# A change to a kernel

A Trainium2 kernel in raw Bass. Each change is traced through the code before it is run; then its result is given, and at the end why.

## The inputs

From the reference program:

~~~python
kernel_name = 'mk_adaln_d2_jaxref_r4_6d753e'
~~~

The reference program's inputs, by name, type and shape:

~~~text
L0_attn_X: float32 [2, 2048, 256]
L0_attn_W_q: float32 [256, 256]
L0_attn_W_k: float32 [256, 256]
L0_attn_W_v: float32 [256, 256]
L0_attn_W_o: float32 [256, 256]
L0_ffn_gate_w: float32 [8, 256]
L0_ffn_expert_w: float32 [8, 256, 256]
L0_c: float32 [2, 256]
L0_wmod: float32 [256, 1536]
L1_attn_key: float32 [512, 4, 256]
L1_attn_value: float32 [512, 4, 256]
L1_attn_u_w: float32 [512, 256]
L1_attn_u_b: float32 [512]
L1_attn_v_w: float32 [512, 256]
L1_attn_v_b: float32 [512]
L1_attn_o_w: float32 [256, 512]
L1_attn_o_b: float32 [256]
L1_attn_pos: float32 [8, 511]
L1_attn_zero: float32 [8, 1]
L1_attn_neg: float32 [8, 511]
L1_ffn_ln_w: float32 [256]
L1_ffn_Wg: float32 [256, 8]
L1_ffn_bg: float32 [8]
L1_ffn_W1a: float32 [8, 256, 1024]
L1_ffn_b1a: float32 [8, 1024]
L1_ffn_W1b: float32 [8, 256, 1024]
L1_ffn_b1b: float32 [8, 1024]
L1_ffn_W2: float32 [8, 1024, 256]
L1_ffn_b2: float32 [8, 256]
L1_c: float32 [2, 256]
L1_wmod: float32 [256, 1536]
~~~

## The kernel

This version passes the check below. Parts that the changes do not touch are left out, as marked.

~~~python
from contextlib import ExitStack
import numpy as np
import concourse.bass as bass
from concourse import mybir
F32 = mybir.dt.float32
BF16 = mybir.dt.bfloat16
I32 = mybir.dt.int32
U32 = mybir.dt.uint32
F32R = mybir.dt.float32r
ACT = mybir.ActivationFunctionType
ALU = mybir.AluOpType
AX = mybir.AxisListType
B, T, D = 2, 2048, 256
NTOK = B * T
P = 128
KT = D // P
CH = 512
TPC = CH // P
NCH = NTOK // CH
CPS = T // CH
NT = NTOK // P
H0, DH = 16, 16
HG = 4
NS = B * H0 // HG
JT = T // P
VW = 32
SPLIT = 3
Q_PARTS = (0, 0, 1, 1, 0, 2)
K_PARTS = (0, 1, 0, 1, 2, 0)
QROWS = DH * len(Q_PARTS)
# ... lines 31 to 52 left out
class Count:
    def __init__(self, engine, sem, start=0):
        self.engine, self.sem, self.start, self.n = engine, sem, start, 0
# ... lines 56 to 58 left out
    def wait(self):
        self.engine.wait_ge(self.sem, self.start + self.n)
# ... lines 61 to 63 left out
def first(i):
    return isinstance(i, int) and i == 0
def at(i, step, n):
    return slice(i * step, i * step + n) if isinstance(i, int) else bass.ds(i * step, n)
# ... lines 68 to 75 left out
    def sem(self, name):
        taken = self.nc.alloc_semaphore(name)
        Mem.of_stage.append(taken)
        return taken
SA, CA, GA, SB_, CB, GB = range(6)
def modulation(nc, a, k):
    with ExitStack() as stack:
# ... lines 83 to 90 left out
        loaded = k.constants_loaded
        c_ready, cb_ready, ones_set = m.sem("silu_c_ready"), m.sem("cb_ready"), m.sem("mod_ones_set")
        product, copied, own = m.sem("mod_product"), m.sem("mod_copied"), m.sem("mod_own")
        x_loaded = [m.sem(f"x_loaded{b}") for b in range(B)]
        LOADS = 6
        with nc.Block() as block:
# ... lines 97 to 102 left out
            def _(sp):
                sp.dma_start(cT[:, 0, :, :], a["cT0"]).then_inc(loaded, 16)
                sp.dma_start(cT[:, 1, :, :], a["cT1"]).then_inc(loaded, 16)
                for layer, name in enumerate(("wmod0", "wmod1")):
                    sp.dma_start(wm[:, layer, :, :], a[name].rearrange("(k p) n -> p k n", p=P)).then_inc(loaded, 16)
                sp.dma_start(k.ident[:, :], a["ident"]).then_inc(loaded, 16)
                sp.dma_start(masks[:, :], a["masks"]).then_inc(loaded, 16)
                sp.wait_ge(loaded, 16 * LOADS)
            @block.scalar
            def _(act):
                act.wait_ge(loaded, 16 * LOADS)
# ... lines 114 to 140 left out
            def _(dve):
                nc.vector.memset(ones[:, :], 1.0).then_inc(ones_set, 1)
                dve.wait_ge(ones_set, 1)
# ... lines 144 to 154 left out
                dve.wait_ge(loaded, 16 * LOADS)
                own_n = Count(dve, own)
# ... lines 157 to 162 left out
def guard_gates(nc, k, own, sign, mag):
    for mods in k.mods:
        for which in (GA, GB):
            gate = mods[:, :, which, :]
            own.wait()
            own.add(nc.vector.tensor_scalar(sign, gate, 0.0, 2.0, ALU.is_ge, ALU.mult))
            own.step(nc.vector.scalar_tensor_tensor(out=mag, in0=gate, scalar=-1.0, in1=gate,
                                                    op0=ALU.mult, op1=ALU.max))
            own.step(nc.vector.tensor_scalar(mag, mag, 0.25, None, ALU.max))
            own.step(nc.vector.scalar_tensor_tensor(out=gate, in0=sign, scalar=-1.0, in1=mag,
# ... lines 173 to 175 left out
def aggregate(nc, own, k):
    (mean_e, m2_e), (mean_o, m2_o) = ((k.stats[:, :, i], k.stats[:, :, i + 1]) for i in (1, 4))
    own.add(nc.vector.tensor_tensor(k.mean[:, :], mean_e, mean_o, ALU.add))
    own.add(nc.vector.tensor_tensor(k.spread[:, :], mean_e, mean_o, ALU.subtract))
    own.step(nc.vector.tensor_tensor(k.ve[:, :], m2_e, m2_o, ALU.add))
    own.add(nc.vector.tensor_scalar(k.mean[:, :], k.mean[:, :], 0.5, None, ALU.mult))
    own.add(nc.vector.tensor_scalar(k.ve[:, :], k.ve[:, :], 1.0 / D, EPS, ALU.mult, ALU.add))
    own.step(nc.vector.scalar_tensor_tensor(out=k.spread[:, :], in0=k.spread[:, :], scalar=0.25, in1=k.spread[:, :],
                                            op0=ALU.mult, op1=ALU.mult))
    assert own.n == AGGREGATE_STEPS
    return nc.vector.tensor_tensor(k.ve[:, :], k.ve[:, :], k.spread[:, :], ALU.add)
def row_stats(nc, k, i):
    for u in range(TPC):
        t = at(i * TPC + u, 1, 1)
        nc.vector.bn_stats(out=k.stats[:, t, :].rearrange("p o s -> p (o s)"),
                           in_=k.x[:, t, :].rearrange("p o d -> p (o d)"))
def root(nc, pool, k, norm):
    if norm == 0:
        nc.gpsimd.memset(k.neghalf[:, :], -0.5).then_inc(k.power_set, 1)
        pool.wait_ge(k.power_set, 1)
    pool.wait_ge(k.ve_ready, norm + 1)
    nc.gpsimd.tensor_tensor(k.rstd[:, :], k.ve[:, :], k.neghalf[:, :], ALU.pow).then_inc(k.rstd_ready, 1)
def normalize(nc, k, own, i, h, scale, shift, done):
    for u in range(TPC):
        own.add(nc.vector.tensor_scalar(h[:, u, :], k.x[:, at(i * TPC + u, 1, 1), :].rearrange("p o d -> p (o d)"),
                                        k.mean[:, at(i * TPC + u, 1, 1)], k.rstd[:, at(i * TPC + u, 1, 1)],
                                        ALU.subtract, ALU.mult))
# ... lines 203 to 210 stand in the diff
def load_values(engine, k, s, va, loaded):
    engine.dma_start(va, k.v_scr[s, :, :, :]).then_inc(loaded, 16)
def projections(nc, a, k):
    with ExitStack() as stack:
        m = Mem(nc, stack)
        raw = m.sb("wqkv_raw", [P, KT, 5 * D])
        w = m.sb("wqkv", [P, 2, KT, 5 * D], F32R)
        trig = m.sb("trig", [P, 2, T])
        h = m.sb("h", [P, TPC, D])
        hT = m.sb("hT", [P, 2, 2, KT, CH], F32R)
        rot = m.sb("rot", [P, 2, 2, KT, CH])
        rem = m.sb("rem", [P, 2, KT, CH])
        parts = m.sb("parts", [P, 2, SPLIT, KT, CH], BF16)
        va = raw[:, :, :].rearrange("p k n -> p (k n)")[:, 0:TPC * H0 * VW].rearrange("p (u h w) -> p u h w", u=TPC, h=H0)
        p_t = m.ps("p_t", [P, KT, CH])
        p_qk = m.ps("p_qk", [P, 2, KT, CH])
        p_v = m.ps("p_v", [P, TPC, D])
        w_loaded, trig_loaded = m.sem("w_loaded"), m.sem("trig_loaded")
        w_high, w_ready = m.sem("a_w_high"), m.sem("a_w_ready")
        h_ready, turned, hT_high, hT_ready = m.sem("a_h_ready"), m.sem("a_turned"), m.sem("a_hT_high"), m.sem("a_hT_ready")
        qk_psum, v_psum = m.sem("a_qk_psum"), m.sem("a_v_psum")
        qk_taken, rot_ready = m.sem("a_qk_taken"), m.sem("a_rot_ready")
        rounded, rem_ready, last_part = m.sem("a_rounded"), m.sem("a_rem_ready"), m.sem("a_last_part")
        va_ready, va_stored = m.sem("a_va_ready"), m.sem("a_va_stored")
        parts_stored = [m.sem(f"a_parts_stored{qk}") for qk in range(2)]
        own, ones_set = m.sem("a_own"), m.sem("a_ones_set")
        NHG = H0 // HG
        columns = [slice(0, 2 * D), slice(2 * D, 4 * D), slice(4 * D, 5 * D)]
        def all_chunks(engine, chunk):
            chunk(0, 0)
            chunk(1, 1)
            with engine.Fori(1, NCH // 2 - 1) as i:
                chunk(2 * i, 0)
                chunk(2 * i + 1, 1)
            chunk(NCH - 2, 0)
            chunk(NCH - 1, 1)
        def last_chunk(i):
            return isinstance(i, int) and i == NCH - 1
        with nc.Block() as block:
            @block.sync
            def _(sp):
                def store(i):
                    b = i // CPS
                    c = i % CPS
                    sp.wait_ge(va_ready, i + 1)
                    for hg in range(NHG):
                        sp.dma_start(
                            k.v_scr[at(b * NHG + hg, 1, 1), :, at(c, TPC, TPC), :].rearrange("s p u n -> (s p) u n"),
                            va[:, :, HG * hg:HG * hg + HG, :].rearrange("p u h n -> p u (h n)")).then_inc(va_stored, 16)
                    for qk in range(2):
                        sp.wait_ge(last_part, 2 * i + qk + 1)
                        for part in range(SPLIT):
                            sp.dma_start(
                                k.qk_scr[qk, part][at(b, D, D), at(c, CH, CH)].rearrange("(k p) t -> p k t", p=P),
                                parts[:, qk, part, :, :]).then_inc(parts_stored[qk], 16)
                sp.dma_start(raw[:, :, :], a["wqkv"].rearrange("(k p) n -> p k n", p=P)).then_inc(w_loaded, 16)
                sp.dma_start(trig[:, :, :], a["trig"]).then_inc(trig_loaded, 16)
                with sp.Fori(0, NCH) as i:
                    store(i)
                for qk in range(2):
                    sp.wait_ge(parts_stored[qk], 16 * SPLIT * NCH)
                sp.wait_ge(va_stored, 16 * NHG * NCH)
            @block.gpsimd
            def _(pool):
                def add(i, qk):
                    pool.wait_ge(qk_taken, 4 * i + 2 * qk + 2)
                    if not first(i):
                        pool.wait_ge(last_part, 2 * i + qk - 1)
                    nc.gpsimd.tensor_tensor(rem[:, qk, :, :], rot[:, qk, 0, :, :], rot[:, qk, 1, :, :],
                                            ALU.add).then_inc(rot_ready, 1)
                def split_off(i, qk):
                    pool.wait_ge(rounded, 4 * i + 2 * qk + 2)
                    nc.gpsimd.tensor_tensor(parts[:, qk, 2, :, :], rem[:, qk, :, :], parts[:, qk, 1, :, :],
                                            ALU.subtract).then_inc(last_part, 1)
                def chunk(i, par):
                    for qk in range(2):
# ... lines 287 to 292 stand in the diff
                                            ).then_inc(w_ready, 1)
                all_chunks(pool, chunk)
            @block.vector
            def _(dve):
                def norm(i):
                    c = Count(dve, own, AGGREGATE_STEPS + NORM_STEPS * i)
                    if not first(i):
                        dve.wait_ge(turned, i)
                    normalize(nc, k, c, i, h[:, :, :], k.mod(0, i // CPS, CA), k.mod(0, i // CPS, SA), h_ready)
                    assert c.n == NORM_STEPS
                def rest_of_hT(i, par):
                    dve.wait_ge(hT_high, i + 1)
                    nc.vector.tensor_tensor(hT[:, par, LO, :, :], p_t[:, :, :], hT[:, par, HI, :, :],
                                            ALU.subtract).then_inc(hT_ready, 1)
                def rotate(i, qk):
                    for s in range(2):
                        dve.wait_ge(qk_psum, 4 * i + 2 * qk + s + 1)
                        table = trig[:, s, at(i % CPS, CH, CH)]
                        nc.vector.tensor_tensor(rot[:, qk, s, :, :], p_qk[:, s, :, :],
                                                table.unsqueeze(1).to_broadcast([P, KT, CH]),
                                                ALU.mult).then_inc(qk_taken, 1)
                def split(i, qk):
                    dve.wait_ge(rounded, 4 * i + 2 * qk + 1)
                    nc.vector.tensor_tensor(rem[:, qk, :, :], rem[:, qk, :, :], parts[:, qk, 0, :, :],
                                            ALU.subtract).then_inc(rem_ready, 1)
                def chunk(i, par):
                    if not last_chunk(i):
                        norm(i + 1)
                    if first(i):
                        dve.wait_ge(trig_loaded, 16)
                    else:
                        split(i - 1, 1)
                    rotate(i, 0)
                    if not last_chunk(i):
                        rest_of_hT(i + 1, 1 - par)
                    split(i, 0)
                    rotate(i, 1)
                aggregate(nc, Count(dve, own), k).then_inc(k.ve_ready, 1)
                dve.wait_ge(k.rstd_ready, 1)
# ... lines 332 to 334 left out
                nc.vector.memset(va[:, :, :, :], 1.0).then_inc(ones_set, 1)
                all_chunks(dve, chunk)
                split(NCH - 1, 1)
            @block.scalar
            def _(act):
                def round_hT(i, par):
                    act.wait_ge(turned, i + 1)
                    nc.scalar.activation(hT[:, par, HI, :, :], p_t[:, :, :], ACT.Copy).then_inc(hT_high, 1)
                def take_v(i):
                    act.wait_ge(v_psum, i + 1)
                    if first(i):
                        act.wait_ge(ones_set, 1)
                    else:
                        act.wait_ge(va_stored, 16 * NHG * i)
                    nc.scalar.activation(va[:, :, :, 0:DH], p_v[:, :, :].rearrange("p u (h d) -> p u h d", d=DH),
                                         ACT.Copy).then_inc(va_ready, 1)
                def split(i, qk):
                    act.wait_ge(rot_ready, 2 * i + qk + 1)
                    if not first(i):
                        act.wait_ge(parts_stored[qk], 16 * SPLIT * i)
# ... lines 355 to 379 stand in the diff
                    pe.wait_ge(h_ready, i + 1)
                    if not first(i):
                        pe.wait_ge(hT_ready, i)
                    for kt in range(KT):
                        for u in range(TPC):
                            last = nc.tensor.transpose(p_t[:, kt, u * P:(u + 1) * P], h[:, u, kt * P:(kt + 1) * P],
                                                       k.ident[:, :])
                    last.then_inc(turned, 1)
                def product(i, par, qk):
                    for s in range(2):
                        if not (first(i) and qk == 0):
                            pe.wait_ge(qk_taken, 4 * i + 2 * qk + s - 1)
                        for mb in range(KT):
                            for kt in range(KT):
                                col = (2 * qk + s) * D + mb * P
                                for wp, hp in PRODUCTS:
                                    last = nc.tensor.matmul(p_qk[:, s, mb, :], w[:, wp, kt, col:col + P], hT[:, par, hp, kt, :],
                                                            start=(kt, wp, hp) == (0, HI, HI),
                                                            stop=(kt, wp, hp) == (KT - 1, LO, HI))
                        last.then_inc(qk_psum, 1)
                def chunk(i, par):
                    pe.wait_ge(hT_ready, i + 1)
                    if first(i):
                        pe.wait_ge(w_ready, 3)
                    product(i, par, 0)
                    if not first(i):
                        pe.wait_ge(va_ready, i)
                    for u in range(TPC):
                        for kt in range(KT):
                            for wp, hp in PRODUCTS:
                                last = nc.tensor.matmul(p_v[:, u, :], hT[:, par, hp, kt, u * P:(u + 1) * P],
                                                        w[:, wp, kt, 4 * D:5 * D],
                                                        start=(kt, wp, hp) == (0, HI, HI),
                                                        stop=(kt, wp, hp) == (KT - 1, LO, HI))
                    last.then_inc(v_psum, 1)
                    if not last_chunk(i):
                        turn(i + 1)
                    product(i, par, 1)
                turn(0)
                all_chunks(pe, chunk)
UNITS = sum(TPC * (c + 1) for c in range(CPS))
NBUF = 3
def attention(nc, a, k):
    with ExitStack() as stack:
        m = Mem(nc, stack)
        NPROBS, NSCORES = 3, 3
        qa_rest = m.sb("qa", [P, NBUF - 1, HG, T], BF16)
        ka_rest = m.sb("ka", [P, NBUF - 1, HG, T], BF16)
        va_rest = m.sb("va3", [P, NBUF - 1, JT, HG * VW])
        qa = [k.qa0] + [qa_rest[:, n, :, :] for n in range(NBUF - 1)]
        ka = [k.ka0] + [ka_rest[:, n, :, :] for n in range(NBUF - 1)]
        va = [k.va0] + [va_rest[:, n, :, :] for n in range(NBUF - 1)]
# ... lines 432 to 435 left out
        max_parts = m.sb("max_parts", [P, TPC, SPLIT, HG], BF16)
        max_rows = m.sb("max_rows", [SPLIT * HG, 2, CH], BF16)
# ... lines 438 to 442 left out
        stage_loaded = [m.sem(f"stage_loaded{n}") for n in range(NBUF)]
        scores_ready, probs_ready, probs_used = m.sem("scores_ready"), m.sem("probs_ready"), m.sem("probs_used")
        diag_masked = m.sem("diag_masked")
# ... lines 446 to 449 left out
        ones_set, own, recip_ready = m.sem("ones_set"), m.sem("b_own"), m.sem("recip_ready")
        IDLE = (NS - 1 + 1) % NBUF
        sign, mag = (qa[IDLE][:, n, 0:2 * B * D].bitcast(F32).rearrange("p (b d) -> p b d", b=B) for n in range(2))
        gates_own = m.sem("b_gates_own")
        LOADS = 2 * len(Q_PARTS) + 1
# ... lines 455 to 460 left out
        diag_no = {}
        for n, (c, j) in enumerate(units):
            if j >= TPC * c:
                diag_no[n] = len(diag_no)
        DIAGS = len(diag_no)
# ... lines 466 to 474 left out
        assert (NS - 2) % NBUF == 0
# ... lines 476 to 478 left out
        def all_stages(engine, stage):
            stage(0, 0, True, 1)
            with engine.Fori(0, (NS - 2) // NBUF) as turn:
                for n in range(1, NBUF + 1):
                    stage(NBUF * turn + n, n % NBUF, True, turn + (n + 1) // NBUF + ((n + 1) % NBUF > 0))
            stage(NS - 1, (NS - 1) % NBUF, False, 0)
# ... lines 485 to 492 left out
        def output_at(s, n):
            c, j = units[n]
            if j != AFTER_TURN_O or not c and first(s):
# ... lines 496 to 498 left out
        for n, (c, j) in enumerate(units):
            M_ORDER += [("max", u) for pair in range(2) for u in maxima_of(n, pair, True)]
            S_ORDER += [("exp", HG * n + h) for h in range(HG)]
            if n in TURN_MAXIMA:
                S_ORDER.append(("rows", CPS * TURN_MAXIMA[n][1] + TURN_MAXIMA[n][0]))
            if j == AFTER_TURN_O:
                M_ORDER.append(("out", c - 1))
        M_AT, S_AT = {x: i for i, x in enumerate(M_ORDER)}, {x: i for i, x in enumerate(S_ORDER)}
# ... lines 507 to 512 left out
        def wait_m_bank(pe, s, x, more):
            i = M_AT[x] - 2
            if i < 0:
                what, which = M_ORDER[i]
                which -= NMAX if what == "max" else CPS
                if first(s):
# ... lines 519 to 521 left out
            if first(s) and (what, which) == ("out", -1):
# ... lines 523 to 531 left out
        def wait_s_bank(pe, s, x, more):
            i = S_AT[x] - NSCORES
            if i < 0 and first(s):
# ... lines 535 to 537 left out
            if not more and S_ORDER[i][0] == "rows" and S_ORDER[i][1] >= CPS:
                i -= NSCORES
            what, which = S_ORDER[i]
            if what == "rows":
                pe.wait_ge(max_rows_ready, CPS * (s if i >= 0 else s - 1) + which + 1)
            else:
                pe.wait_ge(probs_ready, HG * UNITS * s + which + 1 - (0 if i >= 0 else HG * UNITS))
        with nc.Block() as block:
            @block.gpsimd
            def _(pool):
                def load(s):
                    if s >= NBUF:
                        pool.wait_ge(probs_used, UNITS * (s - NBUF + 1))
                    load_scores_rows(pool, k, s, qa[s % NBUF], ka[s % NBUF], stage_loaded[s % NBUF])
                    load_values(pool, k, s, va[s % NBUF][:, :, :], stage_loaded[s % NBUF])
                def mask(s, n):
                    c, j = units[n]
                    lo = (j - TPC * c) * P
                    for h in range(HG):
                        pool.wait_ge(probs_ready, HG * (UNITS * s + n) + h + 1)
                        block_ = probs[:, (UNITS * s + n) % NPROBS, h, lo:lo + P]
                        last = nc.gpsimd.affine_select(block_, block_, pattern=[[1, P]], compare_op=ALU.is_ge, fill=0.0, base=0,
                                                       channel_multiplier=-1)
# ... lines 561 to 574 stand in the diff
                    n = CPS * s + c
                    sp.wait_ge(max_rows_ready, n + 1)
                    sp.dma_start(k.max_scr[c % 2], max_rows[:, c % 2, :]).then_inc(max_stored, 16)
                    sp.wait_ge(max_stored, 16 * n + 16)
                    if not first(n):
                        sp.wait_ge(max_placed, 16 * n)
                    sp.dma_start(qa[buf][QROWS:QROWS + SPLIT, :, c * CH:(c + 1) * CH],
                                 k.max_scr[c % 2].rearrange("(o h) t -> o h t", o=SPLIT)).then_inc(max_placed, 16)
                def stage(s, buf, more, loads):
                    for n in range(UNITS):
                        turned = maxima_turned_at(s, n, more)
                        if turned:
                            place(turned[0], (buf + TURN_MAXIMA[n][1]) % NBUF, turned[1])
                for c in range(2):
                    place(0, 0, c)
                all_stages(sp, stage)
            @block.tensor
            def _(pe):
                def maximum(s, buf, u, at_bank):
                    c, i, bank, hp = max_units[u]
                    width = CH if bank < c else P * (i + 1)
                    for hh in range(2):
                        hd = 2 * hp + hh
                        q0 = (c * TPC + i) * P
                        last = nc.tensor.matmul(p_m[:, at_bank, hh, 0:width], qa[buf][0:QROWS, hd, q0:q0 + P],
                                                ka[buf][0:QROWS, hd, bank * CH:bank * CH + width],
# ... lines 601 to 605 left out
                def scores(s, buf, n, h, more):
# ... lines 607 to 610 left out
                    nc.tensor.matmul(p_s[:, s_bank(x, buf), lo:CH], ka[buf][0:QROWS + SPLIT, h, j * P:(j + 1) * P],
                                     qa[buf][0:QROWS + SPLIT, h, c * CH + lo:(c + 1) * CH],
                                     start=True, stop=True).then_inc(scores_ready, 1)
                def values(s, buf, n):
                    c, j = units[n]
                    lo = max(0, j - TPC * c) * P
                    if n in diag_no:
                        pe.wait_ge(diag_masked, DIAGS * s + diag_no[n] + 1)
                    else:
                        pe.wait_ge(probs_ready, HG * (UNITS * s + n) + HG)
                    if j == 0 and (c or not first(s)):
                        pe.wait_ge(o_taken, CPS * s + c)
                    for h in range(HG):
                        last = nc.tensor.matmul(p_o[VW * h:VW * (h + 1), lo:CH], va[buf][:, j, VW * h:VW * (h + 1)],
                                                probs[:, (buf * UNITS + n) % NPROBS, h, lo:CH], start=j == 0, stop=j == TPC * (c + 1) - 1)
                    last.then_inc(probs_used, 1)
                def turn_maxima(n, at_bank):
                    pe.wait_ge(max_parts_ready, n + 1)
                    rows = p_s[:, at_bank, :].bitcast(BF16)
                    for i in range(TPC):
                        last = nc.tensor.transpose(rows[0:SPLIT * HG, i * P:(i + 1) * P],
                                                   max_parts[:, i, :, :].rearrange("p s h -> p (s h)"), k.identb[:, :])
                    last.then_inc(max_turned, 1)
                def turn_outputs(s, c, at_bank):
                    pe.wait_ge(o_taken, CPS * s + c + 1)
                    for u in range(TPC):
                        last = nc.tensor.transpose(p_m[:, at_bank, 0, u * P:(u + 1) * P], o_sb[:, u * P:(u + 1) * P],
                                                   k.ident[:, :])
                    last.then_inc(o_turned, 1)
                def stage(s, buf, more, loads):
                    nbuf = (buf + 1) % NBUF
# ... lines 642 to 647 stand in the diff
                            if pair:
                                if n:
                                    values(s, buf, n - 1)
                                elif not first(s):
                                    values(s - 1, (buf - 1) % NBUF, UNITS - 1)
                            for u in maxima_of(n, pair, more):
                                if u == NMAX:
                                    pe.wait_ge(stage_loaded[nbuf], 16 * LOADS * loads)
                                wait_m_bank(pe, s, ("max", u), more)
                                if u < NMAX:
                                    maximum(s, buf, u, m_bank(("max", u)))
                                else:
                                    maximum(s + 1, nbuf, u - NMAX, m_bank(("max", u)))
                        turned = maxima_turned_at(s, n, more)
                        if turned:
                            x = ("rows", CPS * TURN_MAXIMA[n][1] + TURN_MAXIMA[n][0])
                            wait_s_bank(pe, s, x, more)
                            turn_maxima(CPS * turned[0] + turned[1], s_bank(x, buf))
                        out = output_at(s, n)
                        if out:
                            x = ("out", c - 1)
                            wait_m_bank(pe, s, x, more)
                            turn_outputs(*out, m_bank(x))
                pe.wait_ge(k.stage0_loaded, 16 * LOADS)
                for u in range(2 * MAX_LEAD):
                    if u >= 2:
                        pe.wait_ge(max_taken, u - 1)
# ... lines 675 to 681 stand in the diff
                pe.wait_ge(max_taken, NMAX * NS)
                turn_outputs(NS - 1, CPS - 1, 0)
            @block.scalar
            def _(act):
                def exponentials(s, buf, n):
                    c, j = units[n]
                    lo = max(0, j - TPC * c) * P
                    if n >= NPROBS or not first(s):
                        act.wait_ge(probs_used, UNITS * s + n - NPROBS + 1)
                    for h in range(HG):
                        act.wait_ge(scores_ready, HG * (UNITS * s + n) + h + 1)
                        nc.scalar.activation(probs[:, (buf * UNITS + n) % NPROBS, h, lo:CH],
                                             p_s[:, s_bank(("exp", HG * n + h), buf), lo:CH], ACT.Exp,
                                             scale=DH ** -0.5).then_inc(probs_ready, 1)
                def take_o(s, c, n_last):
                    act.wait_ge(probs_used, UNITS * s + n_last + 1)
                    nc.scalar.activation(o_sb[:, :], p_o[:, :], ACT.Copy).then_inc(o_taken, 1)
                def take_rows(n, c, at_bank):
                    act.wait_ge(max_turned, n + 1)
                    if not (isinstance(n, int) and n < 2):
                        act.wait_ge(max_stored, 16 * (n - 1))
                    nc.scalar.activation(max_rows[:, c % 2, :], p_s[:, at_bank, :].bitcast(BF16)[0:SPLIT * HG, 0:CH],
                                         ACT.Copy).then_inc(max_rows_ready, 1)
                def stage(s, buf, more, loads):
                    for n, (c, j) in enumerate(units):
# ... lines 707 to 709 left out
                        elif j == AFTER_O and not first(s):
                            take_o(s - 1, CPS - 1, UNITS - 1)
                        turned = maxima_turned_at(s, n, more)
                        if turned:
                            at_bank = s_bank(("rows", CPS * TURN_MAXIMA[n][1] + TURN_MAXIMA[n][0]), buf)
# ... lines 715 to 718 left out
                take_o(NS - 1, CPS - 1, UNITS - 1)
            @block.vector
            def _(dve):
# ... lines 722 to 727 left out
                def split_max(s, c):
                    n = CPS * s + c
                    step = Count(dve, own, MAX_OWN * n)
                    dve.wait_ge(max_taken, NMAX * s + sum(ends_chunk(u) * (u + 1) for u in range(NMAX) if max_units[u][0] == c))
                    if not first(n):
                        dve.wait_ge(max_turned, n)
                    part = [max_parts[:, :, q, :].rearrange("p i h -> p h i") for q in range(SPLIT)]
# ... lines 735 to 754 left out
                def stage(s, buf, more, loads):
                    for n, (c, j) in enumerate(units):
# ... lines 757 to 771 left out
                dve.wait_ge(probs_used, UNITS * (NS - 2) + 1)
                guard_gates(nc, k, Count(dve, gates_own), sign, mag)
                divide(NS - 1, CPS - 1, 0)
def output_projection(nc, a, k):
    with ExitStack() as stack:
# ... lines 777 to 788 left out
        with nc.Block() as block:
            @block.sync
            def _(sp):
                def load(i, par):
                    sp.dma_start(xin[:, par, :, :],
                                 a["x"][at(i, CH, CH), :].rearrange("(u p) d -> p u d", p=P)).then_inc(x_loaded[par], 16)
                sp.dma_start(w[:, :, :], a["woT"].rearrange("(k p) n -> p k n", p=P)).then_inc(w_loaded, 16)
                load(0, 0)
                load(1, 1)
                with sp.Fori(1, NCH // 2) as i:
                    for par in range(2):
                        sp.wait_ge(x1_ready, 2 * i + par - 1)
                        load(2 * i + par, par)
            @block.scalar
            def _(act):
                def chunk(i):
                    if not first(i):
                        act.wait_ge(turned, i)
                    nc.scalar.activation(still[:, :, :], k.x[:, at(i, TPC, TPC), :], ACT.Copy).then_inc(still_ready, 1)
                    act.wait_ge(turned, i + 1)
                    if not first(i):
                        act.wait_ge(product, i)
                    nc.scalar.activation(aT[:, :, :], p_t[:, :, :], ACT.Copy).then_inc(aT_ready, 1)
                chunk(0)
                with act.Fori(1, NCH) as i:
                    chunk(i)
            @block.tensor
            def _(pe):
                def chunk(i):
                    pe.wait_ge(still_ready, i + 1)
                    for kt in range(KT):
                        for u in range(TPC):
                            last = nc.tensor.transpose(p_t[:, kt, u * P:(u + 1) * P], still[:, u, kt * P:(kt + 1) * P],
                                                       k.ident[:, :])
                    last.then_inc(turned, 1)
                    pe.wait_ge(aT_ready, i + 1)
                    if not first(i):
                        pe.wait_ge(scaled, i)
                    for u in range(TPC):
                        for kt in range(KT):
                            last = nc.tensor.matmul(p_o[:, u, :], aT[:, kt, u * P:(u + 1) * P], w[:, kt, :],
                                                    start=kt == 0, stop=kt == KT - 1)
                    last.then_inc(product, 1)
                pe.wait_ge(w_loaded, 16)
                chunk(0)
                with pe.Fori(1, NCH) as i:
                    chunk(i)
            @block.vector
            def _(dve):
                with dve.Fori(0, NCH // 2) as turn:
# ... lines 839 to 849 left out
def top1_experts(nc, a, k):
# ... lines 851 to 853 left out
    with ExitStack() as stack:
# ... lines 855 to 861 left out
        top, top_at, same = m.sb("c_top", [P, 1]), m.sb("c_top_at", [P, 1]), m.sb("c_same", [P, E0])
# ... lines 863 to 868 left out
        loaded = m.sem("c_loaded")
# ... lines 870 to 875 left out
        own = m.sem("c_own")
        zeros, zeros_set, slots_zeroed = m.sb("zeros", [P, ZW]), m.sem("zeros_set"), m.sem("slots_zeroed")
        LOADS, PICKS = 3, 3
        def all_tiles(engine, tile):
            tile(0, 0, 2)
            tile(1, 1, 2)
            with engine.Fori(1, NT // 2 - 1) as i:
# ... lines 883 to 888 left out
        with nc.Block() as block:
            @block.sync
            def _(sp):
                sp.dma_start(raw_gate[:, :, :], a["gateT"].rearrange("(k p) n -> p k n", p=P)).then_inc(loaded, 16)
                sp.dma_start(iota[:, :], a["iota8"]).then_inc(loaded, 16)
                sp.dma_start(raw[:, :, :], a["expertT"].rearrange("(k p) n -> p k n", p=P)).then_inc(loaded, 16)
                sp.wait_ge(loaded, 16 * LOADS)
# ... lines 896 to 901 left out
            def _(pool):
# ... lines 903 to 907 left out
                def tile(t, par, more):
                    if more == 2:
                        scale(t + 2, par)
                    if not first(t):
# ... lines 912 to 916 left out
                    if not first(t):
# ... lines 918 to 933 left out
            def _(act):
# ... lines 935 to 937 left out
                def tile(t, par, more):
                    if more:
                        round_hT(t + 1, 1 - par)
                    if not first(t):
# ... lines 942 to 947 left out
                act.wait_ge(loaded, 16 * LOADS)
# ... lines 949 to 954 left out
            def _(pe):
                def turn(t, par):
                    pe.wait_ge(h_ready, t + 1)
                    if not first(t):
# ... lines 959 to 968 left out
                def choose(t, par):
                    pe.wait_ge(hT_ready, t + 1)
                    if not first(t):
                        pe.wait_ge(onehot_ready, t)
                    product(p_g[:, :], t, par, lambda part, kt: gate[:, part, kt, :], gate_psum)
                def experts(t, par, bank):
                    if first(t):
                        pe.wait_ge(w_ready, bank + 2)
                    elif bank < BANKS // 2:
# ... lines 978 to 993 left out
            def _(dve):
# ... lines 995 to 1023 left out
                def tile(t, par, more):
# ... lines 1025 to 1036 left out
                    if not first(t):
# ... lines 1038 to 1041 left out
                aggregate(nc, Count(dve, own), k).then_inc(k.ve_ready, 1)
                dve.wait_ge(k.rstd_ready, 2)
# ... lines 1044 to 1049 left out
def layer1(nc, a, k):
    with ExitStack() as stack:
# ... lines 1052 to 1077 left out
        same, rest = m.sb("r_same", [P, PAIR, E1]), m.sb("r_rest", [P, PAIR, E1])
# ... lines 1079 to 1085 left out
        count, nhalf, both = m.sb("r_count", [P, E1]), m.sb("r_nhalf", [P, E1]), m.sb("r_both", [P, 2, E1])
# ... lines 1087 to 1104 left out
        power_set, own = m.sem("l_power_set"), m.sem("l_own")
# ... lines 1106 to 1111 left out
        ve_ready, rstd_ready = m.sem("l_ve_ready"), m.sem("l_rstd_ready")
# ... lines 1113 to 1120 left out
        LAST = CPS - 1
# ... lines 1122 to 1125 left out
        turn_no = {x: n for n, x in enumerate(turn_order)}
        products = [(1, n, f) for n in range(B) for f in range(FB1)] + [(0, n, f) for n in range(B) for f in range(FB1)]
        groups = [(c, 0, B) for c in range(LAST)] + [(LAST, 0, 1), (LAST, 1, B)]
        G = len(groups)
# ... lines 1130 to 1136 left out
        with nc.Block() as block:
# ... lines 1138 to 1161 left out
            def _(pool):
# ... lines 1163 to 1165 left out
                def bias_rows(j):
# ... lines 1167 to 1169 left out
                    rows = h[:, j // B % 2, j % B, :, :]
                    nc.gpsimd.tensor_tensor(rows, rows, ob_all[:, :].unsqueeze(1).to_broadcast([P, TPC, D]), ALU.add).then_inc(biased, 1)
                def deviation(j):
                    pool.wait_ge(ve_ready, j + 1)
                    nc.gpsimd.tensor_tensor(k.rstd[:, rows_of(j)], k.ve[:, rows_of(j)], k.neghalf[:, 0:TPC], ALU.pow).then_inc(rstd_ready, 1)
# ... lines 1175 to 1177 left out
                def scatter(g, lo, hi):
                    c, n0, n1 = groups[g]
                    size = (n1 - n0) * TPC
# ... lines 1181 to 1316 left out
            def _(pe):
# ... lines 1318 to 1349 left out
                def scores(j):
# ... lines 1351 to 1355 left out
                    elif j >= B:
# ... lines 1357 to 1362 left out
                def ranks(g):
                    c, n0, n1 = groups[g]
                    size = (n1 - n0) * TPC
# ... lines 1366 to 1408 left out
            def _(dve):
                c_own = Count(dve, own)
# ... lines 1411 to 1417 left out
                def center(j, rows, scale, shift, done):
                    for u in range(TPC):
                        t = rows_of(j).start + u
                        c_own.add(nc.vector.tensor_scalar(rows[:, u, :], k.x[:, t, :], k.mean[:, t:t + 1], k.rstd[:, t:t + 1],
                                                          ALU.subtract, ALU.mult))
                    c_own.wait()
                    tt(rows, rows, k.mod(1, j % B, scale), ALU.mult)
                    nc.vector.tensor_tensor(rows, rows, k.mod(1, j % B, shift), ALU.add).then_inc(done, 1)
# ... lines 1426 to 1429 left out
                def center_n(j):
                    dve.wait_ge(rstd_ready, j + 1)
# ... lines 1432 to 1445 left out
                def weigh(j):
# ... lines 1447 to 1449 left out
                    rows = xn_all[:, rows_of(j), :]
                    nc.vector.tensor_tensor(rows, rows, ln_all[:, :].unsqueeze(1).to_broadcast([P, TPC, D]),
# ... lines 1452 to 1488 left out
                def spread(j):
                    rows = rows_of(j)
                    (mean_e, m2_e), (mean_o, m2_o) = ((k.stats[:, rows, i], k.stats[:, rows, i + 1]) for i in (1, 4))
                    mean, ve, sp = k.mean[:, rows], k.ve[:, rows], k.spread[:, rows]
# ... lines 1493 to 1504 left out
                def choose(g):
                    c, n0, n1 = groups[g]
                    size, lo, hi = (n1 - n0) * TPC, n0 * TPC, n1 * TPC
                    if g == 0:
                        dve.wait_ge(route_loaded, 16 * ROUTE_LOADS)
                    dve.wait_ge(logits_taken, B * c + n1)
# ... lines 1511 to 1528 left out
                def place(g):
                    c, n0, n1 = groups[g]
                    size = (n1 - n0) * TPC
# ... lines 1532 to 1535 left out
                    for q in range(2):
                        tt(same[:, 0:size, :], onehot[:, q, 0:size, :], run[:, 0:size, :], ALU.mult)
                        c_own.step(nc.vector.tensor_reduce(out=slot[:, 0:size], in_=same[:, 0:size, :], op=ALU.add, axis=AX.X))
                        dst = k.slots[:, q, :].rearrange("p (n c u) -> p n c u", n=B, c=CPS)[:, n0:n1, c, :]
                        nc.vector.tensor_copy(dst, slot[:, 0:size].rearrange("p (n u) -> p n u", n=n1 - n0)).then_inc(slots_ready, 1)
# ... lines 1541 to 1624 left out
                for q, place in enumerate((lin, lone_lin[:, :])):
# ... lines 1626 to 1640 left out
                c_own.step(nc.vector.tensor_copy(k.rows[:, :], lone_lin[:, :]))
# ... lines 1642 to 1653 left out
def routed_experts(nc, a, k):
    with ExitStack() as stack:
# ... lines 1656 to 1694 left out
        with nc.Block() as block:
            @block.sync
            def _(sp):
                def load(t):
                    size, par = SIZES[t], t % 2
                    if t:
                        sp.wait_ge(turned, t)
                    row = sp.value_load(k.rows[0:1, t:t + 1], min_val=0, max_val=NSLOT - ST)
                    sp.dma_start(x[:, 0:size // P, :], k.x_slots[bass.ds(row, size), :].rearrange("(u p) d -> p u d", p=P)
                                 ).then_inc(x_loaded, 16)
                    if t >= 2:
                        sp.wait_ge(w1_ready, PIECES1 * (t - 1))
                        sp.wait_ge(w2_ready, PIECES2 * (t - 1))
                    e = sp.value_load(k.owners[0:1, t:t + 1], min_val=0, max_val=E1 - 1)
                    for ab, src in enumerate((a["W1a"], a["W1b"])):
                        sp.dma_start(raw1[:, par, ab * KT:(ab + 1) * KT, :],
                                     src[bass.ds(e, 1), :, :].rearrange("o (k p) f -> p (o k) f", p=P)
                                     ).then_inc(w1_loaded[par], 16)
                    sp.dma_start(raw2[:, par, :, :], a["W2"][bass.ds(e, 1), :, :].rearrange("o (k p) d -> p (o k) d", p=P)
                                 ).then_inc(w2_loaded[par], 16)
                    if t >= 2:
                        sp.wait_ge(y_ready, t - 1)
                    sp.dma_start(b1[:, par, :], a["b1"][bass.ds(e, 1), :, :].rearrange("o p f -> (o p) f")
                                 ).then_inc(b_loaded[par], 16)
                    sp.dma_start(b2[:, par, :], a["b2"][bass.ds(e, 1), :].rearrange("o d -> (o d)").partition_broadcast(P)
                                 ).then_inc(b_loaded[par], 16)
                def store(t):
                    size = SIZES[t]
                    row = sp.value_load(k.rows[0:1, t:t + 1], min_val=0, max_val=NSLOT - ST)
# ... lines 1724 to 1726 left out
                load(0)
                load(1)
                for t in range(2, NTILES):
                    load(t)
# ... lines 1731 to 1735 left out
            def _(pe):
# ... lines 1737 to 1773 left out
                for t in range(NTILES):
                    pe.wait_ge(xT_ready, t + 1)
                    for f in range(FB):
# ... lines 1777 to 1781 left out
                        elif t:
# ... lines 1783 to 1867 left out
            def _(pool):
                for t in range(NTILES):
                    for q, (which, n) in enumerate(pieces):
# ... lines 1871 to 1874 left out
def combine(nc, a, k, out):
    with ExitStack() as stack:
# ... lines 1877 to 1881 left out
        done, own = m.sem("g_done"), m.sem("g_own")
        OWN = 2 * TPC + 1
        with nc.Block() as block:
            @block.gpsimd
            def _(pool):
                for i in range(NCH):
# ... lines 1888 to 1896 left out
            def _(dve):
                def chunk(i, par, turns, early):
                    c = Count(dve, own, OWN * i)
                    dve.wait_ge(gathered[par], 16 * 2 * TPC * (turns + 1))
                    if not early:
                        dve.wait_ge(stored[par], 16 * turns)
                    for u in range(TPC):
                        c.add(nc.vector.tensor_scalar(res[:, par, u, :], ys[:, par, 0, u, :],
                                                      k.weights[:, 0, at(i * TPC + u, 1, 1)], None, ALU.mult))
                    c.wait()
                    for u in range(TPC):
                        c.add(nc.vector.scalar_tensor_tensor(out=res[:, par, u, :], in0=ys[:, par, 1, u, :],
                                                             scalar=k.weights[:, 1, at(i * TPC + u, 1, 1)],
                                                             in1=res[:, par, u, :], op0=ALU.mult, op1=ALU.add))
                    c.wait()
                    c.step(nc.vector.tensor_tensor(res[:, par, :, :], res[:, par, :, :], k.mod(1, i // CPS, GB), ALU.mult))
                    nc.vector.tensor_tensor(res[:, par, :, :], res[:, par, :, :], k.x[:, at(i, TPC, TPC), :],
                                            ALU.add).then_inc(done, 1)
                    assert c.n == OWN
                chunk(0, 0, 0, True)
                chunk(1, 1, 0, True)
                with dve.Fori(1, NCH // 2) as i:
                    chunk(2 * i, 0, i, False)
                    chunk(2 * i + 1, 1, i, False)
            @block.sync
            def _(sp):
                with sp.Fori(0, NCH // 2) as i:
# ... lines 1924 to 1927 left out
                for par in range(2):
                    sp.wait_ge(stored[par], 16 * (NCH // 2))
class Kept:
    def __init__(self, nc, m):
# ... lines 1932 to 1939 left out
        self.constants_loaded, self.stage0_loaded = m.sem("constants_loaded"), m.sem("stage0_loaded")
        self.power_set, self.ve_ready, self.rstd_ready = m.sem("power_set"), m.sem("ve_ready"), m.sem("rstd_ready")
# ... lines 1942 to 1944 left out
        self.owners, self.rows = m.sb("owners", [P, NTILES], I32), m.sb("rows", [P, NTILES], I32)
# ... lines 1946 to 1948 left out
        self.qk_rows = dram("qk_scr", [2 * SPLIT * B * D, T], BF16)
        self.v_scr = dram("v_scr", [NS, P, JT, HG * VW])
        self.x_slots, self.y_slots = dram("x_slots", [NSLOT, D]), dram("y_slots", [NSLOT, D])
        self.max_scr = dram("max_scr", [2, SPLIT * HG, CH], BF16)
        self.qk_scr = {(qk, part): self.qk_rows[(qk * SPLIT + part) * B * D:(qk * SPLIT + part + 1) * B * D, :]
                       for qk in range(2) for part in range(SPLIT)}
# ... lines 1955 to 1959 left out
    for sem in Mem.of_stage:
        nc.sync.sem_clear(sem)
    for sem in Mem.cleared:
        nc.release_semaphore(sem)
    Mem.of_stage, Mem.cleared = [], Mem.of_stage
def program(nc, a, out):
    Mem.cleared = []
    with ExitStack() as stack:
# ... lines 1968 to 1970 left out
        with ExitStack() as block0:
# ... lines 1972 to 1974 left out
            with ExitStack() as first_stage:
                f = Mem(nc, first_stage)
                k.qa0, k.ka0 = f.sb("qa0", [P, HG, T], BF16), f.sb("ka0", [P, HG, T], BF16)
                k.va0 = f.sb("va0", [P, JT, HG * VW])
# ... lines 1979 to 2041 left out
~~~

## The check

Each version is built for the chip and then run in the instruction-level simulator with its race detector on. The run must end, and the outputs must be finite and agree with the reference within bounds. A version can fail by a data race, a semaphore race, a deadlock, NaN or inf, wrong values, a read of memory that it has not written, or a refusal by the build. The simulator fills memory that was never written with NaN and refuses most reads of bytes that still belong to an earlier tile.

## Change 1, to the kernel above

~~~diff
--- before.py
+++ after.py
@@ -203,8 +203,9 @@
     own.wait()
     own.step(nc.vector.tensor_tensor(h, h, scale, ALU.mult))
     nc.vector.tensor_tensor(h, h, shift, ALU.add).then_inc(done, 1)
-def load_scores_rows(engine, k, s, qa, ka, loaded):
-    for g, (qp, kp) in enumerate(zip(Q_PARTS, K_PARTS)):
+def load_scores_rows(engine, k, s, qa, ka, loaded, groups=range(len(Q_PARTS))):
+    for g in groups:
+        qp, kp = Q_PARTS[g], K_PARTS[g]
         for dst, qk, part in ((qa, 0, qp), (ka, 1, kp)):
             src = k.qk_scr[qk, part][s * HG * DH:(s + 1) * HG * DH, :].rearrange("(h d) t -> d h t", h=HG)
             engine.dma_start(dst[DH * g:DH * (g + 1), :, :], src).then_inc(loaded, 16)
@@ -287,6 +288,7 @@
                         add(i, qk)
                         split_off(i, qk)
                 root(nc, pool, k, 0)
+                nc.gpsimd.memset(k.ka0[QROWS:QROWS + SPLIT, :, :], 1.0)
                 for n, cols in enumerate(columns):
                     pool.wait_ge(w_high, n + 1)
                     nc.gpsimd.tensor_tensor(w[:, LO, :, cols], raw[:, :, cols], w[:, HI, :, cols], ALU.subtract
@@ -355,25 +357,28 @@
                     nc.scalar.activation(parts[:, qk, 0, :, :], rem[:, qk, :, :], ACT.Copy).then_inc(rounded, 1)
                     act.wait_ge(rem_ready, 2 * i + qk + 1)
                     nc.scalar.activation(parts[:, qk, 1, :, :], rem[:, qk, :, :], ACT.Copy).then_inc(rounded, 1)
-                def load_first_stage():
-                    for qk in range(2):
-                        act.wait_ge(parts_stored[qk], 16 * SPLIT * CPS)
-                    act.wait_ge(va_stored, 16 * NHG * CPS)
-                    load_scores_rows(act, k, 0, k.qa0, k.ka0, k.stage0_loaded)
-                    load_values(act, k, 0, k.va0[:, :, :], k.stage0_loaded)
+                def load_first_stage(third):
+                    if third == 0:
+                        for qk in range(2):
+                            act.wait_ge(parts_stored[qk], 16 * SPLIT * CPS)
+                        act.wait_ge(va_stored, 16 * NHG * CPS)
+                    load_scores_rows(act, k, 0, k.qa0, k.ka0, k.stage0_loaded, range(2 * third, 2 * third + 2))
+                    if third == 2:
+                        load_values(act, k, 0, k.va0[:, :, :], k.stage0_loaded)
                 def chunk(i, par):
-                    if isinstance(i, int) and i == NCH - 2:
-                        load_first_stage()
                     if not last_chunk(i):
                         round_hT(i + 1, 1 - par)
                     take_v(i)
                     split(i, 0)
                     split(i, 1)
+                    if isinstance(i, int) and CPS <= i < CPS + 3:
+                        load_first_stage(i - CPS)
                 act.wait_ge(w_loaded, 16)
                 for cols in columns:
                     nc.scalar.activation(w[:, HI, :, cols], raw[:, :, cols], ACT.Copy).then_inc(w_high, 1)
                 round_hT(0, 0)
-                all_chunks(act, chunk)
+                for i in range(NCH):
+                    chunk(i, i % 2)
             @block.tensor
             def _(pe):
                 def turn(i):
@@ -561,14 +566,16 @@
                     last.then_inc(diag_masked, 1)
                 for s in range(1, NBUF):
                     load(s)
-                for rows in ka:
-                    last = nc.gpsimd.memset(rows[QROWS:QROWS + SPLIT, :, :], 1.0)
-                last.then_inc(ones_set, 1)
                 for s in range(NS):
                     for n in diag_no:
                         mask(s, n)
-                    if s + NBUF < NS:
-                        load(s + NBUF)
+                        if diag_no[n] == 2 * TPC - 1:
+                            if s == 0:
+                                for rows in ka[1:]:
+                                    last = nc.gpsimd.memset(rows[QROWS:QROWS + SPLIT, :, :], 1.0)
+                                last.then_inc(ones_set, 1)
+                            elif s + NBUF - 1 < NS:
+                                load(s + NBUF - 1)
             @block.sync
             def _(sp):
                 def place(s, buf, c):
@@ -642,6 +649,8 @@
                     for n, (c, j) in enumerate(units):
                         if j == 0:
                             pe.wait_ge(max_placed, 16 * (CPS * s + c + 1))
+                            if c == 0 and not first(s):
+                                pe.wait_ge(ones_set, 1)
                         for pair in range(2):
                             scores(s, buf, n, 2 * pair, more)
                             scores(s, buf, n, 2 * pair + 1, more)
@@ -675,7 +684,6 @@
                     maximum(0, 0, u, u % 2)
                     if ends_chunk(u):
                         turn_maxima(max_units[u][0], max_units[u][0])
-                pe.wait_ge(ones_set, 1)
                 all_stages(pe, stage)
                 values(NS - 1, (NS - 1) % NBUF, UNITS - 1)
                 pe.wait_ge(att_ready, CPS * NS)
~~~

### Trace

1. The diff, hunk by hunk.
- Hunk 1: `load_scores_rows` gains `groups`; DMAs into `qa`/`ka` rows `DH*g:DH*(g+1)`, semaphore `loaded`.
- Hunk 2: GpSimd memset of `k.ka0[96:99]` (QROWS = 96, SPLIT = 3) added in `projections`, with no increment.
- Hunk 3: ScalarE `load_first_stage(third)` split in three, at the end of chunks 4, 5, 6; `all_chunks` replaced by a Python loop; touches `parts_stored`, `va_stored`, `k.stage0_loaded`, `qk_scr`, `v_scr`.
- Hunk 4: attention GpSimd: the `ka[1:]` memsets and `ones_set` move after diagonal unit 7 of stage 0; `load(s + 2)` moves to the same point of stage s >= 1.
- Hunk 5: TensorE waits `ones_set >= 1` at `c == 0` of every stage but the first.
- Hunk 6: the TensorE wait on `ones_set` before `all_stages` is removed.

2. Constants: NCH = 8, CPS = 4, TPC = 4, NHG = 4, NS = 8, NBUF = 3, UNITS = 4+8+12+16 = 40, LOADS = 13. Diagonal units are n = 0–3, 8–11, 20–23, 36–39, so DIAGS = 16 and `diag_no[n] == 7` is n = 11. `units` is left out; this order follows from `j >= TPC * c` and the UNITS sum.

3. Hunk 1 and the DMA count. Thirds 0, 1, 2 give groups {0,1}, {2,3}, {4,5}: 12 DMAs, plus `load_values` once, 13 in all. The total of 208 equals `pe.wait_ge(k.stage0_loaded, 16 * LOADS)`. Only the full count is waited on. Callers without `groups` still cover 0–5.

4. Hunk 3, `va_stored`. At third 0 (end of chunk 4) ScalarE waits `va_stored >= 64`·4 = 256. `take_v(4)` already waited for `16 * NHG * 4` = 256. Could stores of chunk 4 have made up that count? They need `va_ready >= 5`, which `take_v(4)` raises only after its wait. The count 256 there meant chunks 0–3 complete. The new wait is already covered by an earlier wait on the same engine.

5. Hunk 3, `parts_stored[qk] >= 192`. `split(4, qk)` waits `16 * SPLIT * 4` = 192 before writing `parts[:, qk, 0]`. Stores of chunk 4 need `last_part >= 9 + qk`, which needs `rounded >= 18 + 2qk`, raised after that wait. So 192 was met by chunks 0–3 alone. Can the repeated wait be met by different increments? The semaphore has been observed at 192 on this engine and never drops, so the repeat is implied. The earlier version also re-waited 192 at chunk 6, when the count had reached 240, which is the same form.

6. Do the loads collide with stores in flight? Stage 0 reads `qk_scr` rows 0:64 of each part, all T columns. Chunks 4–7 have b = 1 and write rows 256:512. `v_scr[0]` is read; chunks 4–7 write `v_scr[4..7]`. The ranges are disjoint. Thirds 1 and 2 are issued later on the same sequencer, behind the waits of third 0.

7. The unrolled loop. `all_chunks` ran chunks 0, 1, then 2–5 in the `Fori`, then 6, 7, with parity i % 2. `chunk(i, i % 2)` gives the same order and the same wait values. `first` and `last_chunk` still fire at 0 and 7.

8. Hunk 2, legality and neighbours. The operand is SBUF, bf16, starting at partition 96, the same form as the removed `memset(rows[QROWS:QROWS + SPLIT])`. `ka0` is allocated in `first_stage`. The calls of the stages are left out, but `projections` already used `k.ka0`. The DMAs write rows 0:96, disjoint from 96:99. The previous Pool instruction writes `k.rstd`, the next writes `w[:, LO]`; neither shares bytes with it.

9. Hunk 2, who orders the memset before its reader? The reader is `scores` of stage 0, through `ka[buf][0:QROWS + SPLIT]`, and hunk 6 removes the wait that covered it. The memset has no increment. Later Pool instructions raise `w_ready`, which TensorE waits on (`pe.wait_ge(w_ready, 3)`). The Trainium skill, GPSIMD Engine Reference, says an instruction completes when all eight cores have drained their writes, and each core takes instructions in turn. It warns that consecutive Pool instructions are no barrier between cores. That does not bite here, since the consumer waits on a later instruction's completion and core 6 (partitions 96–111) did the memset first. A stage boundary also lies between writer and reader: semaphores are cleared there. The printed `w_ready` chain carries the order.

10. Hunks 4–6, `ones_set`. It is raised once, to 1. In stage 0 Pool issues the memsets after `mask(0, 11)`, which needs `probs_ready >= 48`; TensorE stage 0 has no `ones_set` wait, so no cycle forms. Stages 1–6 run in the `Fori` with s a register, so `first(s)` is false; stage 7 is an int other than 0. All wait before their first `scores`. Early reads of `ka[nbuf]` by `maximum` take rows 0:96 only. Loads 1 and 2 write rows 0:96, apart from the memset rows. Whether VectorE uses `ones_set` in its left-out lines is not printed.

11. Hunk 4, which loads occur? Loads 1 and 2 come up front. For s = 1..5, `s + 2 < 8` gives loads 3..7, the same set as the old s + 3 for s = 0..4. Per-buffer counts on `stage_loaded` are unchanged.

12. Is each load safe? `load(3)` waits `probs_used >= 40`, the end of `values(0, ·, 39)`. Matmuls complete in program order, so all reads of buffer 0 in stage 0 are done. `load(7)` at s = 5 waits 200, for buffer 1, last used by stage 4.

13. Can the later load deadlock? `load(s + 2)` is issued after `mask(s, 11)`, which needs `probs_ready` of stage s unit 11. `values(s - 1, ·, 39)` was issued at stage s unit 0, so the wait is met. TensorE first needs that buffer at `u == NMAX` in stage s + 1. `place` into `qa[96:99]` follows those maxima, hence the load. Nothing needed up to stage s unit 11 depends on it.

14. `guard_gates` uses `qa[2]` (IDLE = 8 % 3 = 2) after `probs_used >= 241`. The last load into buffer 2 is load 5, issued in stage 3 and waited on in stage 4. The moved schedule leaves this ordered.

15. Weighing. Counts, coverage and waits agree, and no cycle appears. The riskiest new access is the unsignalled memset of `k.ka0[96:99]`, read by stage 0 `scores`. It is closed by `pe.wait_ge(w_ready, 3)`, behind later Pool instructions, with the stage boundary after it. The forecast is a pass.

Verdict before the run: it passes the check (chance of passing: 82 in 100).

### Result

The version failed with a data race.

~~~text
RaceCondition: Serialization hazard (Pool instruction with Q7 core 6 writing SBUF partitions 96-111 then Pool instruction with Q7 core 0 writing SBUF partitions 96-111): the earlier instruction is Pool instruction #9 and engine Pool is only synchronized with Pool instructions through #7 when the current instruction issues; two Q7 cores both reading, or both writing, the same 16 SBUF partitions at the same time can corrupt data and hang the Pool engine (seen on trn2 hardware). Make the Pool engine wait for the earlier instruction's completion before it issues the current one.
Earlier instruction:
I-336 :  PL TensorTensor wait:S[ve_ready]>=1 out=[dt.float32@rstd_set:[[32, 128], [1, 32]]] in=[dt.float32@ve_set:[[32, 128], [1, 32]], dt.float32@neghalf_set:[[32, 128], [1, 32]]] op=AluOpType.pow  update:S[rstd_ready]++1
Current instruction:
I-337 :  PL Memset out=[dt.bfloat16@ka0_set+786432:[[8192, 3], [1, 8192]]] mode=Const constant=16256 
~~~

## Trying a fix

The message names I-336, the `ALU.pow` of `root` (Pool #9), and I-337, the new `memset` of `k.ka0[QROWS:QROWS + SPLIT, :, :]`. The pow covers 128 partitions, so core 6 writes 96-111. The memset starts at partition 96, cores count from there, and core 0 writes them; Pool has waited only through #7. The added memset line set this off. The following `w[:, LO]` subtraction has the reverse hazard. The moved `ka[1:]` memsets have both: `mask(0, 11)` before, `mask(0, 20)` after, since TensorE no longer waits on `ones_set` in stage 0. A repair can supply a Pool completion wait on each side of both groups. Waits keep the new schedule; a reordering alone would still leave full-width Pool neighbours.

~~~diff
--- before.py
+++ after.py
@@ -236,4 +236,5 @@
         parts_stored = [m.sem(f"a_parts_stored{qk}") for qk in range(2)]
         own, ones_set = m.sem("a_own"), m.sem("a_ones_set")
+        ka0_set = m.sem("a_ka0_set")
         NHG = H0 // HG
         columns = [slice(0, 2 * D), slice(2 * D, 4 * D), slice(4 * D, 5 * D)]
@@ -289,5 +290,7 @@
                         split_off(i, qk)
                 root(nc, pool, k, 0)
-                nc.gpsimd.memset(k.ka0[QROWS:QROWS + SPLIT, :, :], 1.0)
+                pool.wait_ge(k.rstd_ready, 1)
+                nc.gpsimd.memset(k.ka0[QROWS:QROWS + SPLIT, :, :], 1.0).then_inc(ka0_set, 1)
+                pool.wait_ge(ka0_set, 1)
                 for n, cols in enumerate(columns):
                     pool.wait_ge(w_high, n + 1)
@@ -572,7 +575,9 @@
                         if diag_no[n] == 2 * TPC - 1:
                             if s == 0:
+                                pool.wait_ge(diag_masked, diag_no[n] + 1)
                                 for rows in ka[1:]:
                                     last = nc.gpsimd.memset(rows[QROWS:QROWS + SPLIT, :, :], 1.0)
                                 last.then_inc(ones_set, 1)
+                                pool.wait_ge(ones_set, 1)
                             elif s + NBUF - 1 < NS:
                                 load(s + NBUF - 1)
~~~

Each partition-96 memset now starts after the preceding full-width Pool work and finishes before the next. `rstd_ready` is 1 after the pow, `diag_masked` is 8 after unit 11, and both new completion waits need one increment, so Pool waits only on work already issued and no cycle forms. New risks are one more semaphore and left-out uses of `ones_set`. A later fault in the moved loads could have been hidden, but their traced order holds, so a pass is likely. Chance of passing: 86 in 100.

The patched version passed the check.

The patched version passed; it was not run on a chip. The patch cures the fault by real ordering and keeps the split loads and moved memsets, giving up only Pool overlap around both memset groups. No run tested the waits around `ka[1:]` alone. For `ka[1:]`, the old place together with TensorE's wait before `all_stages` also passed, but returning to both would undo that move.

## Why change 1 failed

The rule comes from the message: two Q7 cores must not both read, or both write, the same 16 SBUF partitions at once. Here both write them, in different tensors.

Before the change, only `load` DMAs are printed ahead of the memsets in the attention stage's Pool block. `mask` then waited on `probs_ready`, behind TensorE's `pe.wait_ge(ones_set, 1)`.

The Trainium skill, GPSIMD Engine Reference, agrees that consecutive Pool instructions are no barrier between cores.

The trace in hindsight. Step 8 reached the pair and closed it: "The previous Pool instruction writes `k.rstd`, the next writes `w[:, LO]`; neither shares bytes with it." It assumed that disjoint bytes suffice between Pool instructions, and it called the memset "the same form" as the removed one without comparing neighbours.

Step 9 says "core 6 (partitions 96–111) did the memset first". The message names core 0, so that reason is false, and the missing barrier set aside there matters between the Pool instructions themselves. The message does not fault the step's conclusion about the TensorE reader.

Step 10 never examined the `ka[1:]` memsets beside `mask(0, 11)` and `mask(0, 20)`, where the printed waits leave the same hazard; the patched version orders both sides. Step 15 ranked the memset's TensorE reader as the risk, not its Pool neighbours. The semaphore counts in steps 3 to 5 and 11 to 14 recount correctly, and no run showed a second fault.

To carry over. When a GpSimd instruction is added or moved beside GpSimd instructions whose operands start at another partition, compare partitions and cores as well as bytes. Where two different cores would both read, or both write, the same 16 partitions, check that the earlier instruction's completion is ordered before the later one issues, by Pool's own wait or drain or by a chain through another engine.
